# A change to a kernel

A Trainium2 kernel in raw Bass. Each change is traced through the code before it is run; then its result is given, and at the end why.

## The inputs

The reference program's inputs, by name, type and shape:

~~~text
x: float32 [2, 256, 256]
ctx_768: float32 [2, 4096, 192]
mask_BxS_bf1: bool [2, 256]
mask_BxS2_bf1: bool [2, 4096]
L0_xattn_Wq: float32 [256, 256]
L0_xattn_bq: float32 [256]
L0_xattn_Wk: float32 [192, 256]
L0_xattn_bk: float32 [256]
L0_xattn_Wv: float32 [192, 256]
L0_xattn_bv: float32 [256]
L0_xattn_Wo: float32 [256, 256]
L0_xattn_bo: float32 [256]
L0_attn_Uq: float32 [8, 32, 32]
L0_attn_Vq: float32 [8, 32, 32]
L0_attn_bq: float32 [8, 32]
L0_attn_Uk: float32 [8, 32, 32]
L0_attn_Vk: float32 [8, 32, 32]
L0_attn_bk: float32 [8, 32]
L0_attn_Uv: float32 [8, 32, 32]
L0_attn_Vv: float32 [8, 32, 32]
L0_attn_bv: float32 [8, 32]
L0_ffn_gate_w: float32 [16, 256]
L0_ffn_w1: float32 [16, 256, 128]
L0_ffn_w3: float32 [16, 256, 128]
L0_ffn_w2: float32 [16, 128, 256]
L1_xattn_Wq: float32 [256, 128]
L1_xattn_Wk: float32 [192, 128]
L1_xattn_Wv: float32 [192, 256]
L1_xattn_W_film_in: float32 [256, 512]
L1_xattn_b_film_in: float32 [512]
L1_xattn_W_film_out: float32 [256, 512]
L1_xattn_b_film_out: float32 [512]
L1_xattn_g_norm_in: float32 [256]
L1_xattn_b_norm_in: float32 [256]
L1_xattn_g_norm_out: float32 [256]
L1_xattn_b_norm_out: float32 [256]
L1_xattn_g_ffn: float32 [256]
L1_xattn_b_ffn: float32 [256]
L1_xattn_W1: float32 [256, 1024]
L1_xattn_b1: float32 [1024]
L1_xattn_W2: float32 [1024, 256]
L1_xattn_b2: float32 [256]
L1_xattn_log_dt: float32 [256]
L1_xattn_A_re: float32 [256, 64]
L1_xattn_A_im: float32 [256, 64]
L1_xattn_C_re: float32 [256, 64]
L1_xattn_C_im: float32 [256, 64]
L1_xattn_D_skip: float32 [256]
L1_xattn_mod_gate: float32 []
L1_attn_W_Q: float32 [8, 256, 32]
L1_attn_W_K: float32 [8, 256, 32]
L1_attn_W_V: float32 [8, 256, 32]
L1_attn_W_G: float32 [256, 256]
L1_attn_W_O: float32 [256, 256]
L1_attn_gn_weight: float32 [256]
L1_attn_gn_bias: float32 [256]
L1_ffn_W: float32 [32, 256, 256]
L1_ffn_b: float32 [32, 256]
L1_ffn_ids: int32 [8]
L1_ffn_weights: float32 [8]
~~~

## The kernel

This version passes the check below. Parts that the changes do not touch are left out, as marked.

~~~python
import math
import numpy as np
import concourse.bass as bass
from concourse import mybir
F32 = mybir.dt.float32
BF16 = mybir.dt.bfloat16
F32R = mybir.dt.float32r
I32 = mybir.dt.int32
U8 = mybir.dt.uint8
BYTES = {F32: 4, F32R: 4, BF16: 2, I32: 4, U8: 1}
ALU = mybir.AluOpType
ACT = mybir.ActivationFunctionType
AX = mybir.AxisListType
P = 128
D = 256
DC = 192
DCM = DC - P
NB = 2
S = 256
T = NB * S
NT = T // P
S2 = 4096
H0, D0 = 16, 16
BLK = 512
NBB = S2 // BLK
NBLK = NB * NBB
NH = NB * H0
NCH = S2 // P
VW = D0 + 1
NSTK = 3
STACK = ((0, 0, 0), (D0, 1, 0), (2 * D0 + 1, 0, 1))
# ... lines 32 to 37 left out
    def up(self, ins, by=1):
        self.n += by
        return ins.then_inc(self.sem, by)
    def at(self, n):
        return self.sem, self.base + n
class Steps:
    def __init__(self, eng, own):
        self.eng, self.own, self.last = eng, own, None
    def do(self, ins, flag=None):
        flag = flag or self.own
        flag.up(ins)
        self.last = flag
# ... lines 50 to 52 left out
    def then(self, ins, flag=None):
# ... lines 54 to 71 left out
def build(nc, ins, out):
    pe, act, dve, pool, sp = nc.tensor, nc.scalar, nc.vector, nc.gpsimd, nc.sync
    END = nc.sbuf_usable_end // 32 * 32
    marks, flags, idle = [], [], []
    spot = [-(-nc.sbuf_base // 32) * 32]
    def sb(name, shape, dt=F32):
        size = -(-math.prod(shape[1:]) * BYTES[dt] // 32) * 32
        spot[0] += size
        assert spot[0] <= END, (name, spot[0] - END)
        return nc.alloc_sbuf_tensor_at(name, shape, dt, offset=spot[0] - size)
    def phase_begins(at=None):
        marks.append(spot[0])
        spot[0] = spot[0] if at is None else at
# ... lines 85 to 87 left out
        spot[0] = marks.pop()
        idle.extend((f.sem, f.base + f.n) for f in flags.pop())
    def flag(name):
        f = Flag(*idle.pop(0)) if idle else Flag(nc.alloc_semaphore(name), 0)
        flags[-1].append(f)
        return f
# ... lines 94 to 97 left out
    def row(name):
        return ins[name].rearrange("(a n) -> a n", a=1)
    def halves(name):
        return ins[name].rearrange("(k p) n -> p k n", p=P)
    phase_begins()
    bank = nc.alloc_psum_tensor("bank", [P, 8, 512], F32)
    ident = sb("ident", [P, P])
# ... lines 105 to 108 left out
    xn = sb("xn", [P, NT, D])
    xT = sb("xT", [P, 2, T])
# ... lines 111 to 116 left out
    turned, xT_made = flag("turned"), flag("xT_made")
    proj_made, x_added = flag("proj_made"), flag("x_added")
    vec = Steps(dve, flag("vec"))
# ... lines 120 to 129 left out
        ident_made.up(pool.affine_select(out=ident[:, :], in_=ident[:, :], compare_op=ALU.not_equal, fill=1.0,
                                         base=0, pattern=[[-1, P]], channel_multiplier=1))
# ... lines 132 to 152 left out
    def turn_tensor(src, banks=(0, 1)):
        for kt in range(2):
            for i in range(NT):
                t = pe.transpose(bank[:, banks[kt], i * P:(i + 1) * P], src(i, kt), ident[:, :])
            turned.up(t)
    def turn_scalar(k, banks=(0, 1)):
        for kt in range(2):
            act.wait_ge(*turned.at(2 * k + kt + 1))
            xT_made.up(act.copy(xT[:, kt, :], bank[:, banks[kt], :]))
    def project_tensor(srcT, w, bias, first_bank):
        for i in range(NT):
            for kt in range(2):
                t = pe.matmul(bank[:, first_bank + i, 0:D], srcT[:, kt, i * P:(i + 1) * P], w[:, kt, :],
                              start=(kt == 0), stop=(kt == 1 and bias is None))
            if bias is not None:
                t = pe.matmul(bank[:, first_bank + i, 0:D], ones[0:1, 0:P], bias, start=False, stop=True)
            proj_made.up(t)
    def add_vector(k, first_bank):
        for i in range(NT):
            dve.wait_ge(*proj_made.at(NT * k + i + 1))
            vec.do(dve.tensor_tensor(x[:, i, :], bank[:, first_bank + i, 0:D], x[:, i, :], ALU.add), x_added)
    def tokens_of(a):
        return lambda i, kt: a[:, i, kt * P:(kt + 1) * P]
    NSTATE, LA, LB = 64, 32, 8
    W2S = 2 * NSTATE
    HALVINGS = 10
    LATER = END - 2 * S2 * 4 - 4 * 4 * DC * 4
    below = spot[0]
    spot[0] = LATER
    Bp = [sb(f"Bp{c}", [P, 4, LB, 32]) for c in "ri"]
    spot[0] = END - 2 * S2 * 4
    Ap = [sb(f"Ap{c}", [P, 4, LA, 32]) for c in "ri"]
    spot[0] = below
# ... lines 186 to 258 left out
    k_parts_d = nc.dram_tensor("k_parts_d", [NB * D, 2, S2], F32).ap()
# ... lines 260 to 269 left out
    def keys_sync():
# ... lines 271 to 278 left out
        for name, at, n in WEIGHTS:
# ... lines 280 to 283 left out
        for n in range(NBLK):
# ... lines 285 to 287 left out
            cols = slice(blk * BLK, (blk + 1) * BLK)
# ... lines 289 to 306 left out
    def keys_scalar():
# ... lines 308 to 328 left out
        for n in range(NBLK):
# ... lines 330 to 341 left out
            if n in (3, 4):
                act.wait_ge(*turned.at(n - 2))
# ... lines 344 to 406 left out
    def keys_tensor():
# ... lines 408 to 416 left out
        def turn_tokens(kt):
            if kt == 0:
                pe.wait_ge(*ln_made.at(4))
            else:
                pe.wait_ge(*xT_made.at(1))
# ... lines 422 to 424 left out
        def queries(mt):
            pe.wait_ge(*wq_in.at(32))
            pe.wait_ge(*xT_made.at(2))
            if mt:
                pe.wait_ge(*q_taken.at(1))
            for kt in range(2):
                t = pe.matmul(bank[:, 7, :], wq[:, kt, mt * P:(mt + 1) * P], xT[:, kt, :], start=(kt == 0), stop=(kt == 1))
# ... lines 432 to 437 left out
        for n in range(NBLK):
# ... lines 439 to 444 left out
            for m, at in ((0, 0), (1, P), (2, 2 * D)):
                if n:
                    pe.wait_ge(*kl_done.at(3 * (n - 1) + m + 1))
                for k, (w, c) in enumerate(products):
                    t = pe.matmul(bank[:, 2 + m, :], w[:, at:at + P], c[:, :], start=(k == 0), stop=(k == 4))
                k_made.up(t)
            for q in range(BLK // P):
# ... lines 452 to 454 left out
                for k, (w, c) in enumerate(products):
# ... lines 456 to 466 left out
    NP_, HALF_P = NH // 2, P // 2
# ... lines 468 to 470 left out
    ks = [sb(f"ks{j}", [P, S2], F32R) for j in range(2)]
    qs = [sb(f"qs{j}", [P, S], F32R) for j in range(3)]
# ... lines 473 to 486 stand in the diff
    key_in = [[flag(f"key_in{j}{q}") for q in range(4)] for j in range(2)]
    query_in = [flag(f"query_in{j}") for j in range(3)]
# ... lines 489 to 495 stand in the diff
        m, u = p + 1 + (j + LEAD) // 16, (j + LEAD) % 16
        return steps_of(m, u) if m < NP_ else [(NP_ - 1, "rows")] * (m == NP_ and u == 0)
    def beside(p, j):
        return ahead(p, j) + [(p - 1, "sums")] * (j == 4 and p > 0)
    passing = [what for u in range(16) for what in steps_of(0, u)]
    passing += [what for u in range(LEAD) for what in steps_of(1, u)]
    for p in range(NP_):
        for j in range(16):
            passing += beside(p, j)
    passing += [(NP_ - 1, "sums")]
    place = {what: at for at, what in enumerate(passing)}
    def powers_pool():
# ... lines 508 to 544 left out
        keep(Ap[0][:, :, 0, :], AR)
        keep(Ap[1][:, :, 0, :], AI)
        keep(Bp[0][:, :, 1, :], a[0][:, :])
        keep(Bp[1][:, :, 1, :], a[1][:, :])
        gps.then(pool.memset(Bp[0][:, :, 0, :], 1.0))
        gps.then(pool.memset(Bp[1][:, :, 0, :], 0.0))
        def square(cur):
            z, y = zz[cur], zz[1 - cur]
            cmul(y[0][:, :], y[1][:, :], z[0][:, :], z[1][:, :], z[0][:, :], z[1][:, :],
                 *(q[:, 0, 0:4, :].rearrange("p a g -> p (a g)") for q in (s1, s2)))
            return 1 - cur
        def extend(pw, m, cur):
            zb = [q[:, :].rearrange("p (q a g) -> p q a g", q=4, a=1).to_broadcast([P, 4, min(m, LA // 4), 32]) for q in zz[cur]]
            for lo in range(0, m, LA // 4):
                n = min(m, LA // 4)
                cmul(pw[0][:, :, m + lo:m + lo + n, :], pw[1][:, :, m + lo:m + lo + n, :],
                     pw[0][:, :, lo:lo + n, :], pw[1][:, :, lo:lo + n, :],
                     zb[0], zb[1], s1[:, :, 0:n, :], s2[:, :, 0:n, :])
        cur = 0
        for m in (2, 4):
            cur = square(cur)
            extend(Bp, m, cur)
        for m in (1, 2, 4, 8, 16):
# ... lines 568 to 573 stand in the diff
                sp.wait_ge(*st_made.at(UNITS * (p - 2)))
            for a in range(2):
                query_in[p % 3].up(sp.dma_start(qs[p % 3][HALF_P * a:HALF_P * a + NROW, :].bitcast(F32),
                                                q_stack_d[2 * p + a]), 16)
# ... lines 578 to 602 stand in the diff
            if u == 0:
                pe.wait_ge(*query_in[p % 3].at(32 * (p // 3 + 1)))
                if p < 2:
                    pe.wait_ge(*kones_in[p].at(32))
            if u % 4 == 0:
                pe.wait_ge(*key_in[p % 2][c // 2].at(96 * (p // 2 + 1)))
            if at >= 2:
                pe.wait_ge(*max_read.at(at - 1))
            for a in range(2):
                rows = slice(HALF_P * a, HALF_P * a + NROW)
                t = pe.matmul(bank[:, 2 * (at % 2) + a, :], qs[p % 3][rows, qt * P:(qt + 1) * P],
                              ks[p % 2][rows, c * 512:(c + 1) * 512], start=True, stop=True)
            max_made.up(t)
        def turn_rows(p):
            at = place[p, "rows"]
            pe.wait_ge(*nmax_made.at(p + 1))
            pe.wait_ge(*max_read.at(at - 1))
            for qt in range(2):
                t = pe.transpose(bank[:, 2 * (at % 2), qt * P:(qt + 1) * P], nmax[:, qt, :], ident[:, :])
            max_made.up(t)
        def add_quarters(p):
            at = place[p, "sums"]
            pe.wait_ge(*oT_copied.at(p + 1))
            pe.wait_ge(*max_read.at(at - 1))
            for a in range(2):
                for qt in range(2):
                    t = pe.matmul(bank[:, 2 * (at % 2), (2 * a + qt) * 32:(2 * a + qt) * 32 + VW],
                                  oT[:, a * S + qt * P:a * S + (qt + 1) * P], fold[:, :], start=True, stop=True)
            max_made.up(t)
        def scores(p, j):
            at = UNITS * p + 2 * j
            if j == 0:
                pe.wait_ge(*max_read.at(place[p, "rows"] + 1))
            if at >= 2:
                pe.wait_ge(*p_made.at(at - 1))
            for c in range(2):
                k0 = (2 * j + c) * P
                for a in range(2):
                    rows = slice(HALF_P * a, HALF_P * a + NROW)
                    t = pe.matmul(bank[:, 4 + (at + a) % 3, c * S:(c + 1) * S], ks[p % 2][rows, k0:k0 + P],
# ... lines 643 to 645 left out
        def weigh(p, g, a):
            at = UNITS * p + 4 * g
            b, h = p // (H0 // 2), 2 * p % H0 + a
# ... lines 649 to 651 left out
            for c in range(4):
                t = pe.matmul(bank[32 * c:32 * c + VW, 7, a * S:(a + 1) * S], V[:, b * NCH + 4 * g + c, h, :],
                              pT[:, (at + 2 * (c // 2) + a) % 8, c % 2 * S:(c % 2 + 1) * S],
                              start=(g == 0 and a == 0), stop=(g == G - 1 and a == 1))
            pv_made.up(t)
# ... lines 657 to 660 left out
                max_step(p, u)
        def weigh_half(step):
# ... lines 663 to 668 stand in the diff
            pass_on(*passing[at])
        for p in range(NP_):
            for j in range(16):
                scores(p, j)
                for what in ahead(p, j):
                    pass_on(*what)
# ... lines 675 to 690 stand in the diff
                                          ones[0:1, :].rearrange("p (a n) -> p a n", a=1).to_broadcast([1, 8, 512])), 16)
        def exps(p, u):
            at = UNITS * p + u
            act.wait_ge(*st_made.at(at + 1))
            if at >= 8:
                act.wait_ge(*pv_made.at(2 * (at // 4 - 2) + 1 + at % 2))
            p_made.up(act.activation(pT[:, at % 8, :], bank[:, 4 + at % 3, :], ACT.Exp))
        def sum_out(p):
            act.wait_ge(*pv_made.at(16 * (p + 1)))
            if p:
                act.wait_ge(*max_made.at(place[p - 1, "sums"] + 1))
            oT_copied.up(act.copy(oT[:, :], bank[:, 7, :]))
        for p in range(NP_):
            for u in range(UNITS):
                exps(p, u)
# ... lines 706 to 712 stand in the diff
            dve.wait_ge(*max_made.at(at + 1))
            b0 = 2 * (at % 2)
            max_read.up(dve.tensor_reduce(rmax[p % 2][:, :, qt, c], bank[:, b0:b0 + 2, :], AX.X, ALU.max))
            if u == 15:
                dve.wait_ge(*max_read.at(at + 1))
                nmax_made.up(dve.tensor_reduce(nmax[:, :, :].rearrange("p t (a m) -> p a t m", a=2)[:, :, :, MAX_ROW],
                                               rmax[p % 2][:, :, :, :], AX.X, ALU.max, negate=True))
        def copy_rows(p):
            at = place[p, "rows"]
            dve.wait_ge(*max_made.at(at + 1))
            for a in range(2):
# ... lines 724 to 741 stand in the diff
            fold_made.up(dve.tensor_copy(fold[32 * q:32 * q + 32, :], ident[0:32, 0:VW]))
        dve.wait_ge(*nmax_zeroed.at(1))
        for p, u in passing:
# ... lines 745 to 759 stand in the diff
    HA, DA = 8, 32
    NU = 2 * NT
# ... lines 762 to 781 left out
    sA = sb("sA", [P, HA, S])
# ... lines 783 to 791 left out
    def low_sync():
# ... lines 793 to 795 left out
        for k, c in enumerate("qk"):
            lowb_in.up(sp.dma_start(lowb[:, k, :], ins["L0_attn_b" + c].rearrange("(m h) d -> (h d) m", m=2)), 16)
        lowb_in.up(sp.dma_start(lowbv[:, 0, :], ins["L0_attn_bv"].rearrange("h d -> (h d)").rearrange("(a n) -> a n", a=1)
                                .to_broadcast([P, D])), 16)
# ... lines 800 to 802 left out
        for k, n in enumerate(("in", "out")):
            film_w_in.up(sp.dma_start(film[:, k, :, :], halves("L1_xattn_W_film_" + n)), 16)
# ... lines 805 to 811 left out
    def low_tensor():
# ... lines 813 to 824 left out
        for m in range(2):
            pe.wait_ge(*xT_made.at(5 + m))
# ... lines 827 to 898 left out
    def low_vector():
# ... lines 900 to 933 left out
        def divide(u):
            i, m = u // 2, u % 2
            dve.wait_ge(*oA_made.at(u + 1))
            o = bank[:, 4 + 2 * m, 0:256].rearrange("p (h d) -> p h d", h=4)
            vec.then(dve.reciprocal(rA[:, :], o[:, :, DA]))
            vec.then(dve.tensor_tensor(oA[:, :, :], o[:, :, 0:DA],
                                       rA[:, :].rearrange("p (h a) -> p h a", a=1).to_broadcast([P, 4, DA]), ALU.mult), oA_read)
            vec.then(dve.tensor_tensor(x[:, i, m * P:(m + 1) * P], x[:, i, m * P:(m + 1) * P],
                                       oA[:, :, :].rearrange("p h d -> p (h d)"), ALU.add))
# ... lines 943 to 968 left out
        flag(n) for n in ("gate_in", "gw_turned", "gwT_made", "lg_made", "nm_made", "prob_made", "gu_made", "gate_done",
                          "hid_done", "y_made", "y_added"))
# ... lines 971 to 984 left out
    def moe_tensor():
        pe.wait_ge(*film_w_in.at(64))
        for kt in range(2):
# ... lines 988 to 993 left out
        for kt in range(2):
# ... lines 995 to 997 left out
        pe.wait_ge(*xT_made.at(8))
# ... lines 999 to 1011 left out
        def up(e):
            j = e % 2
            pe.wait_ge(*w_in[e % 4].at(48 * (e // 4 + 1)))
            if e >= 2:
                pe.wait_ge(*hid_done.at(e - 1))
            for k in range(2):
                for kt in range(2):
                    t = pe.matmul(bank[:, 2 * j + k, :], w13[e % 4][:, k, kt, :], xT[:, kt, :], start=(kt == 0), stop=(kt == 1))
            gu_made.up(t)
# ... lines 1021 to 1107 left out
    H1, D1, KTOP = 4, 32, 32
    MASK_ROW = 3 * D1
    NROW1 = MASK_ROW + 1
    NTL, NGRP = NB * 2 * H1, NB * 2
    xkeep_d = nc.dram_tensor("xkeep_d", [2, P, NT, D], F32).ap()
    K_d = nc.dram_tensor("K_d", [S, D], F32).ap()
# ... lines 1114 to 1119 left out
    K1s = [sb(f"K1s{h}", [P, S2], F32R) for h in range(H1)]
    ahead_top = spot[0]
    spot[0] = ahead_top - H1 * S2 * 4
    tabs = sb("tabs", [P, 4, 2, S])
# ... lines 1124 to 1135 left out
    assert spot[0] <= ahead_top
    spot[0] = ahead_top
    qs1 = sb("qs1", [P, NB * H1, S], F32R)
    total = [sb("total0", [P, S2])]
    work = [sb(f"work{i}", [P, S2]) for i in range(3)]
    prepared = spot[0]
    spot[0] = prepared - S2 * 4
    xt_, xh_, norm_in = sb("xt_", [P, NT, D]), sb("xh_", [P, NT, D]), sb("norm_in", [P, 2, D])
    assert spot[0] <= prepared
    spot[0] = LATER + 2 * 4 * LB * 32 * 4
    wq1, wq3 = sb("wq1", [P, 2, P]), sb("wq3", [P, 2 * H1, 3, D1])
    assert spot[0] <= END - 2 * S2 * 4
    spot[0] = prepared
    k1_in = [[flag(f"k1_in{h}{k}") for k in range(4)] for h in range(H1)]
    wq1_in, norm_in_in, wq3_made, qone_made, q1_made, q1_high, q1_low, xh_made1, x_kept = (flag(n) for n in (
        "wq1_in", "norm_in_in", "wq3_made", "qone_made", "q1_made", "q1_high", "q1_low", "xh_made1", "x_kept"))
    def load_keys1(b, h, k):
        cols = slice(k * 1024, (k + 1) * 1024)
        r = slice(b * P + h * D1, b * P + (h + 1) * D1)
# ... lines 1155 to 1160 stand in the diff
            load_keys1(0, 0, k)
        for k, n in enumerate(("g_norm_in", "b_norm_in")):
            norm_in_in.up(sp.dma_start(norm_in[:, k, :], row("L1_xattn_" + n).to_broadcast([P, D])), 16)
        for h in range(1, H1):
# ... lines 1165 to 1167 left out
        for k, a in enumerate((xt_, xh_)):
            x_kept.up(sp.dma_start(xkeep_d[k], a[:, :, :]), 16)
    def prep_pool():
# ... lines 1171 to 1173 left out
        wq3_made.up(pool.tensor_scalar(wq3[:, :, :, :], wq1[:, :, :].rearrange("p k (h a d) -> p (k h) a d", h=H1, a=1)
                                       .to_broadcast([P, 2 * H1, 3, D1]), 1.0, 0.0, ALU.mult, ALU.add))
        pool.wait_ge(*norm_in_in.at(32))
        pool.wait_ge(*wq3_made.at(1))
        pool.wait_ge(*ln_made.at(4 * 5))
        xh_made1.up(pool.tensor_tensor(xh_[:, :, :], xh_[:, :, :], norm_in[:, 0:1, :].to_broadcast([P, NT, D]), ALU.mult))
# ... lines 1180 to 1185 stand in the diff
        pe.wait_ge(*xT_made.at(10))
        for h in range(H1):
            for kt in range(2):
                t = pe.matmul(bank[0:MASK_ROW, 4 + h, :], wq3[:, kt * H1 + h, :, :].rearrange("p a d -> p (a d)"), xT[:, kt, :],
                              start=(kt == 0), stop=(kt == 1))
            q1_made.up(t)
# ... lines 1192 to 1197 stand in the diff
            q1_high.up(act.activation(qs1[0:MASK_ROW, h:NB * H1:H1, :], bank[0:MASK_ROW, 4 + h, :].rearrange("p (b s) -> p b s", b=NB),
                                      ACT.Identity, scale=1.0 / math.sqrt(D1)))
    def prep_vector():
# ... lines 1201 to 1203 left out
        low = slice(2 * D1, MASK_ROW)
        for h in range(H1):
            dve.wait_ge(*q1_high.at(h + 1))
            q1_low.up(dve.scalar_tensor_tensor(qs1[low, h:NB * H1:H1, :], bank[low, 4 + h, :].rearrange("p (b s) -> p b s", b=NB),
                                               1.0 / math.sqrt(D1), qs1[low, h:NB * H1:H1, :], ALU.mult, ALU.subtract))
# ... lines 1209 to 1211 left out
    NQ = 8
# ... lines 1213 to 1229 left out
    assert spot[0] <= LATER, spot[0] - LATER
    spot[0] = LATER
    cn = [sb(f"cn{j}", [P, 4, DC]) for j in range(NCN)]
# ... lines 1233 to 1239 stand in the diff
    cn_in = [flag(f"cn_in{j}") for j in range(NCN)]
    s_made, s_taken, sel, over_made, over_summed, over_in, exact, picked = (flag(n) for n in (
        "s_made", "s_taken", "sel", "over_made", "over_summed", "over_in", "exact", "picked"))
    lsum_made, ebias_made, added, below_made, e_summed = (flag(n) for n in (
        "lsum_made", "ebias_made", "added", "below_made", "e_summed"))
# ... lines 1245 to 1251 stand in the diff
        return 3 * (t // H1) + t % H1
    LAST = NTL - 1
    LATE = NTL - 2
    def pieces_of(s, k):
        return ([("cut", s - 2, k)] * (2 <= s <= NTL) + [("new", s + 1, k)] * (s + 1 < NTL)
                + [("cut", LAST, k - 1)] * (s == NTL and k > 0))
    order = [("new", 0, k) for k in range(4)]
    for s in range(NTL + 1):
        for k in range(4):
# ... lines 1261 to 1270 stand in the diff
            sp.wait_ge(*K_copied.at(2 * t + 2))
            for q in range(4):
                at = t * P + q * 32
                K_stored.up(sp.dma_start(K_d.rearrange("(a b) d -> b a d", b=LB)[:, :, at:at + 32],
                                         kst[t][32 * q:32 * q + LB, :, :]), 16)
        def load_context(at):
            if at >= NCN:
                sp.wait_ge(*c0_made.at(at - NCN + 1))
            cn_in[at % NCN].up(sp.dma_start(cn[at % NCN][:, :, :],
                                            ctxn_d[at // (2 * NQ)][:, at % NQ * 4:at % NQ * 4 + 4, :]), 16)
        for at in range(NCN):
            load_context(at)
        def after_cut(t):
            sp.wait_ge(*s_made.at(nth["cut", t, 3] + 1))
        at = NCN
        for s in range(6, NTL + 1):
            if s < 6 + H1:
# ... lines 1288 to 1290 left out
            if s == NTL - 1:
                after_cut(LAST - 3)
                for k in range(4):
                    tabs_in.up(sp.dma_start(tabs[:, k, :, :], ins["dft"][k].rearrange("(t p) n -> p t n", p=P)), 16)
            if s == NTL:
                after_cut(LAST - 2)
                film_in.up(sp.dma_start(wvf1[:, :, :], wvf_d[0:P]), 16)
                film_in.up(sp.dma_start(wvf2[:, :, :], wvf_d[P:DC]), 16)
                for k, n in enumerate(("in", "out")):
# ... lines 1300 to 1308 stand in the diff
        ff_in.up(sp.dma_start(W1[:, :, :], halves("L1_xattn_W1")), 16)
        after_cut(LAST)
        film_in.up(sp.dma_start(mgate[:, :], ins["L1_xattn_mod_gate"].rearrange("(a n) -> a n", a=1).to_broadcast([P, 1])), 16)
        sp.wait_ge(*K_stored.at(16 * 8))
        KT_in.up(sp.dma_start(KT[:, :, :], K_d.rearrange("(t p) d -> p t d", p=P)), 16)
        while at < NQ * NGRP:
            load_context(at)
            at += 1
        vecs_in.up(sp.dma_start(xt[:, :, :], xkeep_d[0]), 16)
        for k, n in enumerate(("g_ffn", "b_ffn")):
            ff_in.up(sp.dma_start(gcol[:, k, :], ins["L1_xattn_" + n].rearrange("(k p) -> p k", p=P)), 16)
# ... lines 1320 to 1342 stand in the diff
            q = slice(qt * P, (qt + 1) * P)
            b0 = 2 * (at % 3)
            if what == "new":
                pe.wait_ge(*k1_in[h][k].at(64 * (b + 1)))
            else:
                pe.wait_ge(*below_made.at(4 * t + k + 1))
            if at >= 3:
                pe.wait_ge(*s_taken.at(at - 2))
            for c in range(2):
                keys = slice((2 * k + c) * 512, (2 * k + c + 1) * 512)
                m = pe.matmul(bank[:, b0 + c, :], qs1[0:NROW1, b * H1 + h, q], K1s[h][0:NROW1, keys],
                              start=True, stop=(what == "new"))
                if what == "cut":
                    m = pe.matmul(bank[:, b0 + c, :], minus[:, :], below[:, keys], start=False, stop=True)
            s_made.up(m)
        def sum_over(t):
# ... lines 1359 to 1365 stand in the diff
            if grp < NGRP - 1:
                pe.wait_ge(*added.at(4 * (3 * grp + 2) + n // 2 + 1))
            else:
# ... lines 1369 to 1375 stand in the diff
            total_turned.up(m)
        def weigh_quad(grp, n):
            at = NQ * grp + n
            pe.wait_ge(*aT_made.at(at + 1))
            pe.wait_ge(*cn_in[at % NCN].at(16 * (at // NCN + 1)))
            if n == 0 and grp:
                pe.wait_ge(*c0_copied.at(grp))
            for c in range(4):
                m = pe.matmul(bank[:, 7, grp % 2 * 256:grp % 2 * 256 + DC], aT[at % 2][:, c, :], cn[at % NCN][:, c, :],
                              start=(n == 0 and c == 0), stop=(n == NQ - 1 and c == 3))
            c0_made.up(m)
# ... lines 1387 to 1410 stand in the diff
            if n:
                weigh_quad(NGRP - 1, n - 1)
        weigh_quad(NGRP - 1, NQ - 1)
        for i in range(NT):
            pe.wait_ge(*c0_copied.at(i + 1))
            for k, (lo, n) in enumerate(((0, P), (P, DCM))):
                m = pe.transpose(bank[0:n, 4 + k, i * P:(i + 1) * P], c0[:, i, lo:lo + n], ident[:, :])
                if i == NT - 1:
                    c0_turned.up(m)
    def best_scalar():
        def copy_scores(t, k):
# ... lines 1422 to 1424 left out
            if t % H1 == 0 and t >= 3 * H1:
                act.wait_ge(*total_turned.at(NQ * (t // H1 - 2)))
            if t == 3:
                act.wait_ge(*x_kept.at(32))
            if t % H1 and nth_added(t) > 3:
                act.wait_ge(*added.at(4 * (nth_added(t) - 4) + k + 1))
# ... lines 1431 to 1437 stand in the diff
            act.wait_ge(*e_summed.at(t + 1))
            lsum_made.up(act.activation(lsum[:, j:j + 1], ssum[:, j:j + 1], ACT.Ln, scale=float(H1)))
        def exp_bias(t):
            j = t % 2
            act.wait_ge(*lsum_made.at(t + 1))
            ebias_made.up(act.activation(ebias[:, j:j + 1], lsum[:, j:j + 1], ACT.Identity, bias=ntop[:, j:j + 1], scale=-1.0))
        def mark_below(t, k, n):
            act.wait_ge(*picked.at(t + 1))
            if t:
                act.wait_ge(*s_made.at(nth["cut", t - 1, k + n - 1] + 1))
            part = slice(k * 1024, (k + n) * 1024)
            below_made.up(act.activation(below[:, part], home(t)[:, part], ACT.Relu, bias=steep_thr[:, t % 2:t % 2 + 1],
                                         scale=-STEEP), n)
# ... lines 1451 to 1458 left out
        def copy_quad(grp, n):
            at = NQ * grp + n
            act.wait_ge(*total_turned.at(at + 1))
            if at >= 2:
                act.wait_ge(*c0_made.at(at - 1))
# ... lines 1464 to 1473 stand in the diff
        for s in range(NTL + 1):
            for k in range(4):
                for what, t, piece in pieces_of(s, k):
                    if what == "new":
# ... lines 1478 to 1500 stand in the diff
        for k, n in enumerate((P, DCM)):
            act.wait_ge(*c0_turned.at(k + 1))
            c0T_made.up(act.copy(c0T[k][:, :], bank[0:n, 4 + k, :]))
    def best_vector():
# ... lines 1505 to 1526 left out
        def over_to_sbuf(t):
            dve.wait_ge(*over_summed.at(t + 1))
            over_in.up(dve.tensor_copy(over_i[t % 2][:, :], bank[0:1, 6, 0:1]))
        def settle(t):
            j = t % 2
            dve.wait_ge(*over_in.at(t + 1))
# ... lines 1533 to 1544 left out
            picked.up(dve.tensor_scalar(ntop[:, j:j + 1], top[j][:, 0:1], -1.0, None, ALU.mult))
        def add_late(t, k):
            part = slice(k * 1024, (k + 1) * 1024)
            dve.wait_ge(*s_taken.at(nth["cut", t, k] + 1))
            if t == LATE:
# ... lines 1550 to 1552 left out
            late_added.up(dve.tensor_tensor(total[(NGRP - 1) % 3][:, part], total[(NGRP - 1) % 3][:, part], home(t)[:, part], ALU.add))
        def copy_c0(grp):
            dve.wait_ge(*c0_made.at(NQ * (grp + 1)))
            if grp == 0:
                dve.wait_ge(*tmask_made.at(1))
                dve.wait_ge(*K_stored.at(16 * 8))
            c0_copied.up(dve.tensor_scalar(c0[:, grp, :], bank[:, 7, grp % 2 * 256:grp % 2 * 256 + DC], tmask[:, grp:grp + 1],
                                           None, ALU.mult))
        minus_made.up(dve.tensor_scalar(minus[:, :], identb[:, :], -1.0, None, ALU.mult))
        for s in range(NTL + 1):
# ... lines 1563 to 1571 stand in the diff
            if s == 1:
                dve.wait_ge(*tm_in.at(16))
# ... lines 1574 to 1583 stand in the diff
                continue
            acc = total[t // H1 % 3]
            for k in range(4):
                part = slice(k * 1024, (k + 1) * 1024)
# ... lines 1588 to 1593 left out
    HR, DR = 8, 32
# ... lines 1595 to 1598 left out
    rtab = sb("rtab", [P, 4, 2, S])
# ... lines 1600 to 1610 left out
    def ret_load_sync():
        ids_in.up(sp.dma_start(ids[:, :], row("L1_ffn_ids")), 16)
        ids_in.up(sp.dma_start(wts[:, :], row("L1_ffn_weights").to_broadcast([P, KA])), 16)
# ... lines 1614 to 1618 left out
        for k in range(KA):
# ... lines 1620 to 1622 left out
            wsel_in.up(sp.dma_start(bsel[:, k, :], ins["L1_ffn_b"][bass.ds(a, 1), :].to_broadcast([P, D])), 16)
        for c in "GO":
            ret_in.up(sp.dma_start(wr_[c][:, :, :], halves("L1_attn_W_" + c)), 16)
# ... lines 1626 to 1670 left out
    def film_tensor():
# ... lines 1672 to 1711 left out
        turn_tensor(tokens_of(xh), banks=(2, 3))
        pe.wait_ge(*W1g_made.at(2))
        pe.wait_ge(*ff2_in.at(16))
        pe.wait_ge(*xT_made.at(12))
        def up(m):
            if m >= 2:
                pe.wait_ge(*ffh_made.at(m - 1))
            for kt in range(2):
                t = pe.matmul(bank[:, 2 + m % 2, :], W1g[:, kt, m * P:(m + 1) * P], xT[:, kt, :], start=(kt == 0), stop=(kt == 1))
            ff_up.up(t)
# ... lines 1722 to 1735 left out
        turn_scalar(5, banks=(2, 3))
# ... lines 1737 to 1741 left out
    def film_vector():
# ... lines 1743 to 1757 left out
        for kt in range(2):
# ... lines 1759 to 1796 left out
        dve.wait_ge(*xT_made.at(12))
# ... lines 1798 to 1836 left out
    def ret_tensor():
        for kt in range(2):
# ... lines 1839 to 1843 left out
        pe.wait_ge(*xT_made.at(14))
# ... lines 1845 to 1870 left out
        def weigh(n):
# ... lines 1872 to 1875 left out
            for lo, kt, c in ((0, 0, slice(0, 2)), (P, 1, slice(2, 3))):
                for h in range(4):
                    cols = slice((4 * m + h) * DR, (4 * m + h + 1) * DR)
# ... lines 1879 to 1887 left out
        def turn_batch(src, b, to_bank, done):
            for kt in range(2):
                for t_ in range(2):
                    t = pe.transpose(bank[:, to_bank, (2 * kt + t_) * P:(2 * kt + t_ + 1) * P], src(2 * b + t_, kt), ident[:, :])
            done.up(t)
        def project_batch(w, b, done):
            for i in (2 * b, 2 * b + 1):
                for kt in range(2):
                    t = pe.matmul(bank[:, 4 + i, 0:D], xT[:, kt, i * P:(i + 1) * P], w[:, kt, :], start=(kt == 0), stop=(kt == 1))
                done.up(t)
# ... lines 1898 to 1918 left out
        for kt in range(2):
# ... lines 1920 to 2040 left out
~~~

## The check

Each version is built for the chip and then run in the instruction-level simulator with its race detector on. The run must end, and the outputs must be finite and agree with the reference within bounds. A version can fail by a data race, a semaphore race, a deadlock, NaN or inf, wrong values, a read of memory that it has not written, or a refusal by the build. The simulator fills memory that was never written with NaN and refuses most reads of bytes that still belong to an earlier tile.

## Change 1, to the kernel above

~~~diff
--- before.py
+++ after.py
@@ -473,14 +473,14 @@
     pT = sb("pT", [P, 8, 2 * S])
     rmax = [sb(f"rmax{j}", [P, 2, 2, 8]) for j in range(2)]
     nmax = sb("nmax", [P, 2, P])
-    ao = sb("ao", [P, NP_, 2, 2, D0])
+    sums = sb("sums", [P, NP_, 4, VW])
+    wo, bob = sb("wo", [P, 2, D]), sb("bob", [P, 1, D])
     oT = sb("oT", [P, 2 * S])
     fold = sb("fold", [P, VW])
-    rden = sb("rden", [P, 2, 2])
+    rden = sb("rden", [P, NP_, 4])
     s1, s2 = (sb(n, [P, 4, LA // 4, 32]) for n in ("s1", "s2"))
-    wo = pT[:, 2, :].rearrange("p (k n) -> p k n", k=2)
-    bo = pT[0:1, 3, 0:D]
-    aoc = pT[:, 0:2, :].rearrange("p a (t d) -> p (a t) d", t=2)
+    aoc = s1[:, :, :, :].rearrange("p i a g -> p i (a g)")
+    assert spot[0] <= LATER, spot[0]
     powers_made, fold_made, pv_zeroed, nmax_zeroed = (flag(n) for n in (
         "powers_made", "fold_made", "pv_zeroed", "nmax_zeroed"))
     kones_in = [flag(f"kones_in{j}") for j in range(2)]
@@ -489,7 +489,7 @@
     max_made, max_read, nmax_made = (flag(n) for n in ("max_made", "max_read", "nmax_made"))
     st_made, p_made, pv_made, oT_copied, den_made, o_done = (flag(n) for n in (
         "st_made", "p_made", "pv_made", "oT_copied", "den_made", "o_done"))
-    wo_in, aoc_made = flag("wo_in"), flag("aoc_made")
+    wo_in, aoc_made, x_biased = flag("wo_in"), flag("aoc_made"), flag("x_biased")
     def steps_of(m, u):
         return [(m, u)] + [(m - 1, "rows")] * (u == 0 and m > 0)
     def ahead(p, j):
@@ -568,6 +568,15 @@
             cur = square(cur)
             extend(Ap, m, cur)
         powers_made.up(pool.tensor_scalar(Bp[1][:, :, :, :], Bp[1][:, :, :, :], -1.0, 0.0, ALU.mult, ALU.add))
+        pool.wait_ge(*powers_made.at(1))
+        pool.wait_ge(*wo_in.at(32))
+        x_biased.up(pool.tensor_tensor(x[:, :, :], x[:, :, :], bob[:, :, :].to_broadcast([P, NT, D]), ALU.add))
+    def load_key_parts(queue, p, a, q):
+        cols = slice(q * 1024, (q + 1) * 1024)
+        n = 2 * p + a
+        for r0, kp, qp in STACK:
+            key_in[p % 2][q].up(queue.dma_start(ks[p % 2][HALF_P * a + r0:HALF_P * a + r0 + D0, cols].bitcast(F32),
+                                                k_parts_d[n * D0:(n + 1) * D0, kp, cols]), 16)
     def heads_sync():
         def load_queries(p):
             if p >= 3:
@@ -578,25 +587,21 @@
         def load_keys(p, q):
             if p >= 2:
                 sp.wait_ge(*st_made.at(UNITS * (p - 2) + 8 * (q + 1)))
-            cols = slice(q * 1024, (q + 1) * 1024)
             for a in range(2):
-                n = 2 * p + a
-                for r0, kp, qp in STACK:
-                    key_in[p % 2][q].up(sp.dma_start(ks[p % 2][HALF_P * a + r0:HALF_P * a + r0 + D0, cols].bitcast(F32),
-                                                     k_parts_d[n * D0:(n + 1) * D0, kp, cols]), 16)
+                load_key_parts(sp, p, a, q)
         load_queries(0)
-        for q in range(4):
+        load_key_parts(sp, 0, 0, 0)
+        for q in range(1, 4):
             load_keys(0, q)
         load_queries(1)
         for q in range(4):
             load_keys(1, q)
+        wo_in.up(sp.dma_start(wo[:, :, :], halves("L0_xattn_Wo")), 16)
+        wo_in.up(sp.dma_start(bob[:, 0, :], row("L0_xattn_bo").to_broadcast([P, D])), 16)
         for p in range(2, NP_):
             load_queries(p)
             for q in range(4):
                 load_keys(p, q)
-        sp.wait_ge(*pv_made.at(16 * NP_))
-        wo_in.up(sp.dma_start(wo, halves("L0_xattn_Wo")), 16)
-        wo_in.up(sp.dma_start(bo, row("L0_xattn_bo")), 16)
     def heads_tensor():
         def max_step(p, u):
             at, c, qt = place[p, u], u // 2, u % 2
@@ -663,6 +668,22 @@
             last = step // 2 - 1
             if last >= 0:
                 weigh(last // G, last % G, step % 2)
+        def turn_batch(b):
+            pe.wait_ge(*aoc_made.at(2 * b + 2))
+            for kt in range(2):
+                for qt in range(2):
+                    t = pe.transpose(bank[:, 1, (2 * kt + qt) * P:(2 * kt + qt + 1) * P], aoc[:, 2 * b + qt, kt * P:(kt + 1) * P], ident[:, :])
+            turned.up(t)
+        def project_batch(b):
+            pe.wait_ge(*wo_in.at(32))
+            pe.wait_ge(*xT_made.at(2 + b + 1))
+            if b:
+                pe.wait_ge(*x_added.at(2))
+            for i in (2 * b, 2 * b + 1):
+                for kt in range(2):
+                    t = pe.matmul(bank[:, 3, i % 2 * D:(i % 2 + 1) * D], xT[:, kt, i * P:(i + 1) * P], wo[:, kt, :],
+                                  start=(kt == 0), stop=(kt == 1))
+                proj_made.up(t)
         pe.wait_ge(*fold_made.at(4))
         pe.wait_ge(*pv_zeroed.at(1))
         for at in range(place[1, LEAD - 1] + 1):
@@ -675,16 +696,19 @@
                 if j == 4 and p:
                     add_quarters(p - 1)
                 weigh_half(16 * p + j)
+                if p == NP_ - 1 and j == 6:
+                    turn_batch(0)
+                if p == NP_ - 1 and j == 9:
+                    project_batch(0)
         for step in range(16 * NP_, 16 * NP_ + 2):
             weigh_half(step)
         add_quarters(NP_ - 1)
-        pe.wait_ge(*aoc_made.at(NT))
-        turn_tensor(tokens_of(aoc))
-        pe.wait_ge(*xT_made.at(4))
-        pe.wait_ge(*wo_in.at(32))
-        project_tensor(xT, wo, bo, 2)
+        turn_batch(1)
+        project_batch(1)
     def heads_scalar():
         for j in range(2):
+            if j:
+                load_key_parts(act, 0, 1, 0)
             for a in range(2):
                 r = HALF_P * a + MAX_ROW
                 kones_in[j].up(act.dma_start(ks[j][r:r + 1, :].rearrange("p (a n) -> p a n", a=8).bitcast(F32),
@@ -706,7 +730,8 @@
                 if u == 3 and p:
                     sum_out(p - 1)
         sum_out(NP_ - 1)
-        turn_scalar(1)
+        act.wait_ge(*turned.at(4))
+        xT_made.up(act.copy(xT[:, :, S:2 * S], bank[:, 1, :].rearrange("p (k n) -> p k n", k=2)))
     def heads_vector():
         def max_step(p, u):
             at, c, qt = place[p, u], u // 2, u % 2
@@ -724,18 +749,30 @@
                 r = HALF_P * a + MAX_ROW
                 t = dve.tensor_copy(qs[p % 3][r:r + 1, :], bank[r:r + 1, 2 * (at % 2), 0:S])
             max_read.up(t)
-        def divide(p):
+        def take_sums(p):
             at = place[p, "sums"]
-            o = bank[:, 2 * (at % 2), 0:P].rearrange("p (a t k) -> p a t k", a=2, t=2)
             dve.wait_ge(*max_made.at(at + 1))
-            if p:
-                dve.wait_ge(*max_read.at(place[p - 1, "sums"] + 1))
-            den_made.up(dve.reciprocal(rden[:, :, :], o[:, :, :, D0]))
-            dve.wait_ge(*den_made.at(p + 1))
-            for a in range(2):
-                for qt in range(2):
-                    t = dve.tensor_scalar(ao[:, p, a, qt, :], o[:, a, qt, 0:D0], rden[:, a, qt:qt + 1], None, ALU.mult)
-            max_read.up(t)
+            max_read.up(dve.tensor_copy(sums[:, p, :, :], bank[:, 2 * (at % 2), 0:P].rearrange("p (n k) -> p n k", n=4)[:, :, 0:VW]))
+        def divide(b):
+            pairs = slice(b * H0 // 2, (b + 1) * H0 // 2)
+            dve.wait_ge(*max_read.at(place[pairs.stop - 1, "sums"] + 1))
+            if b == 0:
+                dve.wait_ge(*powers_made.at(1))
+            den_made.up(dve.reciprocal(rden[:, pairs, :], sums[:, pairs, :, D0]))
+            dve.wait_ge(*den_made.at(b + 1))
+            for qt in range(2):
+                aoc_made.up(dve.tensor_tensor(
+                    aoc[:, 2 * b + qt, :].rearrange("p (h a d) -> p h a d", h=H0 // 2, a=2),
+                    sums[:, pairs, qt:4:2, 0:D0],
+                    rden[:, pairs, qt:4:2].rearrange("p h (a d) -> p h a d", d=1).to_broadcast([P, H0 // 2, 2, D0]), ALU.mult))
+        def add_batch(b):
+            if b == 0:
+                dve.wait_ge(*turned.at(3))
+                xT_made.up(dve.tensor_copy(xT[:, :, 0:S], bank[:, 1, :].rearrange("p (k n) -> p k n", k=2)))
+                dve.wait_ge(*x_biased.at(1))
+            for i in (2 * b, 2 * b + 1):
+                dve.wait_ge(*proj_made.at(i + 1))
+                vec.do(dve.tensor_tensor(x[:, i, :], bank[:, 3, i % 2 * D:(i % 2 + 1) * D], x[:, i, :], ALU.add), x_added)
         nmax_zeroed.up(dve.memset(nmax[:, :, :], 0.0))
         pv_zeroed.up(dve.memset(bank[:, 7, :], 0.0))
         for q in range(4):
@@ -745,15 +782,15 @@
             if u == "rows":
                 copy_rows(p)
             elif u == "sums":
-                divide(p)
+                if p == NP_ - 2:
+                    divide(0)
+                take_sums(p)
+                if p == NP_ - 2:
+                    add_batch(0)
             else:
                 max_step(p, u)
-        dve.wait_ge(*max_read.at(len(passing)))
-        for i in range(NT):
-            b, qt = i // 2, i % 2
-            aoc_made.up(dve.tensor_copy(aoc[:, i, :].rearrange("p (h a d) -> p h a d", h=H0 // 2, a=2),
-                                        ao[:, b * H0 // 2:(b + 1) * H0 // 2, :, qt, :]))
-        add_vector(0, 2)
+        divide(1)
+        add_batch(1)
     run(heads_sync, powers_pool, heads_vector, heads_scalar, heads_tensor)
     phase_ends()
     phase_ends()
@@ -1155,6 +1192,21 @@
         for s, part in enumerate((0, 1, 0)):
             k1_in[h][k].up(sp.dma_start(K1s[h][s * D1:(s + 1) * D1, cols].bitcast(F32), k1_parts_d[r, part, cols]), 16)
         k1_in[h][k].up(sp.dma_start(K1s[h][MASK_ROW:NROW1, cols].bitcast(F32), mask_d[b:b + 1, cols]), 16)
+    kst = [a.rearrange("p i d -> p (i d)").rearrange("p (a g) -> p a g", a=LA) for a in (xn[:, :, :], xT[:, :, :])]
+    K_made, K_copied, K_stored = flag("K_made"), flag("K_copied"), flag("K_stored")
+    def kernel_sixteenth(at, k_bank):
+        for i in range(4 * at, 4 * at + 4):
+            hs, g = slice(i // 32 * NSTATE, (i // 32 + 1) * NSTATE), i % 32
+            for c in range(2):
+                for q in range(4):
+                    m = pe.matmul(bank[32 * q:32 * q + LB, k_bank, i % 16 * LA:(i % 16 + 1) * LA],
+                                  Bp[c][hs, q, :, g], Ap[c][hs, q, :, g], start=(c == 0), stop=(c == 1))
+        if at % 4 == 3:
+            K_made.up(m)
+    def copy_kernel(n, k_bank):
+        act.wait_ge(*K_made.at(n + 1))
+        K_copied.up(act.copy(kst[n // 2][:, :, n % 2 * 16:n % 2 * 16 + 16].rearrange("p a g -> p g a"),
+                             bank[:, k_bank, :].rearrange("p (g a) -> p g a", a=LA)))
     def prep_sync():
         wq1_in.up(sp.dma_start(wq1[:, :, :], halves("L1_xattn_Wq")), 16)
         for k in range(4):
@@ -1180,6 +1232,9 @@
         pool.wait_ge(*xh_made1.at(1))
         xh_made1.up(pool.tensor_tensor(xh_[:, :, :], xh_[:, :, :], norm_in[:, 1:2, :].to_broadcast([P, NT, D]), ALU.add))
     def prep_tensor():
+        pe.wait_ge(*powers_made.at(1))
+        for at in range(4):
+            kernel_sixteenth(at, 2)
         pe.wait_ge(*ln_made.at(4 * 4))
         turn_tensor(tokens_of(xt_))
         pe.wait_ge(*wq3_made.at(1))
@@ -1192,6 +1247,7 @@
     def prep_scalar():
         norm_scalar(3)
         turn_scalar(4)
+        copy_kernel(0, 2)
         norm_scalar(4)
         for h in range(H1):
             act.wait_ge(*q1_made.at(h + 1))
@@ -1233,7 +1289,6 @@
     total += [sb(f"total{i}", [P, S2]) for i in (1, 2)]
     aT = [xT[:, j, :].rearrange("p (c q) -> p c q", c=4) for j in range(2)]
     c0 = xn[:, :, 0:DC]
-    kst = [a.rearrange("p i d -> p (i d)").rearrange("p (a g) -> p a g", a=LA) for a in (xn[:, :, :], xT[:, :, :])]
     ctxn_d = ins["ctx_768"].rearrange("b (c p) d -> b p c d", p=P)
     flagged = dve.alloc_register("flagged")
     minus_made = flag("minus_made")
@@ -1245,7 +1300,6 @@
     late_added = flag("late_added")
     total_turned, aT_made, c0_made, c0_copied, tm_in, tmask_made, c0_turned, c0T_made = (flag(n) for n in (
         "total_turned", "aT_made", "c0_made", "c0_copied", "tm_in", "tmask_made", "c0_turned", "c0T_made"))
-    K_made, K_copied, K_stored = flag("K_made"), flag("K_copied"), flag("K_stored")
     def home(t):
         return total[t // H1 % 3] if t % H1 == 0 else work[(3 * (t // H1) + t % H1 - 1) % 3]
     def nth_added(t):
@@ -1261,10 +1315,15 @@
             order += pieces_of(s, k)
     order += [("cut", LAST, 3)]
     nth = {what: at for at, what in enumerate(order)}
-    def quads(s):
-        grp, k = (s - 6) // H1, (s - 6) % H1
-        return [(grp, n) for n in ((0, 1), (2, 3, 4), (5, 6, 7), ())[k]] if s >= 6 and grp < NGRP - 1 else []
-    K_SHARE = (2, 1, 1)
+    quads = {}
+    for grp in range(NGRP - 1):
+        first = 4 * grp + 6
+        spots = [(first + j // 2, j % 2 * 2) for j in range(NQ)]
+        if grp == NGRP - 2:
+            spots = [(first, 0), (first, 2)] + [(first + 1, k) for k in range(4)] + [(first + 2, k) for k in range(2)]
+        for n, (s, k) in enumerate(spots):
+            quads[4 * s + k] = (grp, n)
+    K_FROM, K_BANK = 4, 7
     def best_sync():
         tm_in.up(sp.dma_start(tm8[:, :], ins["mask_BxS_bf1"].rearrange("b (t p) -> p (b t)", p=P)), 16)
         for t in range(2):
@@ -1300,9 +1359,10 @@
                     film_in.up(sp.dma_start(gb[:, k, :], row("L1_xattn_b_film_" + n).to_broadcast([P, 2 * D])), 16)
                 for k, n in enumerate(NAMES):
                     vecs_in.up(sp.dma_start(vecs[:, k, :], row("L1_xattn_" + n).to_broadcast([P, D])), 16)
-            for _ in quads(s):
-                load_context(at)
-                at += 1
+            for k in range(4):
+                if 4 * s + k in quads:
+                    load_context(at)
+                    at += 1
         after_cut(LAST - 1)
         sp.wait_ge(*x_kept.at(32))
         film_in.up(sp.dma_start(xh[:, :, :], xkeep_d[1]), 16)
@@ -1320,23 +1380,6 @@
         ff_in.up(sp.dma_start(b1[:, :], ins["L1_xattn_b1"].rearrange("(k p) -> p k", p=P)), 16)
         ff2_in.up(sp.dma_start(W2[:, :, :], halves("L1_xattn_W2")), 16)
     def best_tensor():
-        made = [0]
-        def kernel_share(n):
-            for at in range(4 * made[0], 4 * (made[0] + n)):
-                if at % 16 == 0:
-                    if at:
-                        pe.wait_ge(*K_copied.at(at // 16))
-                    else:
-                        pe.wait_ge(*powers_made.at(1))
-                        pe.wait_ge(*q1_low.at(H1))
-                hs, g = slice(at // 32 * NSTATE, (at // 32 + 1) * NSTATE), at % 32
-                for c in range(2):
-                    for q in range(4):
-                        m = pe.matmul(bank[32 * q:32 * q + LB, 7, at % 16 * LA:(at % 16 + 1) * LA],
-                                      Bp[c][hs, q, :, g], Ap[c][hs, q, :, g], start=(c == 0), stop=(c == 1))
-                if at % 16 == 15:
-                    K_made.up(m)
-            made[0] += n
         def piece(what, t, k):
             b, qt, h = t // 8, t // H1 % 2, t % H1
             at = nth[what, t, k]
@@ -1359,7 +1402,7 @@
             pe.wait_ge(*over_made.at(t + 1))
             if t:
                 pe.wait_ge(*over_in.at(t))
-            pe.wait_ge(*aT_made.at(sum(len(quads(s)) for s in range(t + 1))))
+            pe.wait_ge(*aT_made.at(total_turned.n))
             over_summed.up(pe.matmul(bank[0:1, 6, 0:1], over[:, :], ones[:, 0:1], start=True, stop=True))
         def turn_quad(grp, n):
             at = NQ * grp + n
@@ -1369,7 +1412,7 @@
                 pe.wait_ge(*late_added.at(4 + n // 2 + 1))
             if at:
                 pe.wait_ge(*aT_made.at(at))
-            pe.wait_ge(*over_in.at(min(NTL, 4 * grp + 6 + (n >= 2) + (n >= 5))))
+            pe.wait_ge(*over_in.at(over_summed.n))
             for c in range(4):
                 k0 = (4 * n + c) * P
                 m = pe.transpose(bank[:, 6, c * P:(c + 1) * P], total[grp % 3][:, k0:k0 + P], ident[:, :])
@@ -1387,24 +1430,28 @@
         pe.wait_ge(*qone_made.at(1))
         pe.wait_ge(*q1_low.at(1))
         for k in range(4):
+            if k == 1:
+                pe.wait_ge(*K_copied.at(1))
             if k == 2:
                 pe.wait_ge(*q1_low.at(H1))
             piece("new", 0, k)
         pe.wait_ge(*minus_made.at(1))
-        for s in range(NTL + 1):
-            for k in range(4):
-                for what in pieces_of(s, k):
-                    piece(*what)
-                if k == 0 and 1 <= s <= NTL:
-                    sum_over(s - 1)
-                if s < len(K_SHARE):
-                    kernel_share(K_SHARE[s])
-                if 1 <= k <= len(quads(s)):
-                    turn_quad(*quads(s)[k - 1])
-                if 2 <= k <= len(quads(s)) + 1:
-                    weigh_quad(*quads(s)[k - 2])
-            if len(quads(s)) == 3:
-                weigh_quad(*quads(s)[2])
+        for g in range(4 * (NTL + 1)):
+            s, k = g // 4, g % 4
+            for what in pieces_of(s, k):
+                piece(*what)
+            if s and k == (s < NTL):
+                sum_over(s - 1)
+            if g < 12:
+                if g % 4 == 0:
+                    pe.wait_ge(*K_copied.at(g // 4 + 1))
+                kernel_sixteenth(K_FROM + g, K_BANK)
+            if g - 1 in quads:
+                weigh_quad(*quads[g - 1])
+            if g in quads and g - 1 in quads:
+                turn_quad(*quads[g])
+            if g + 1 in quads and g not in quads:
+                turn_quad(*quads[g + 1])
         piece("cut", LAST, 3)
         for n in range(NQ):
             turn_quad(NGRP - 1, n)
@@ -1431,7 +1478,6 @@
             s_taken.up(act.copy(home(t)[:, k * 1024:(k + 1) * 1024], bank[:, b0:b0 + 2, :].rearrange("p c n -> p (c n)")))
         def sum_best(t):
             j = t % 2
-            act.wait_ge(*picked.at(t + 1))
             e_summed.up(act.activation(etop[:, :], top[j][:, :], ACT.Exp, bias=ntop[:, j:j + 1], accum_out=ssum[:, j:j + 1]))
         def log_sum(t):
             j = t % 2
@@ -1464,10 +1510,6 @@
             else:
                 act.wait_ge(*K_stored.at(16 * 8))
             aT_made.up(act.copy(xT[:, at % 2, :], bank[:, 6, :]))
-        def copy_kernel(n):
-            act.wait_ge(*K_made.at(n + 1))
-            K_copied.up(act.copy(kst[n // 2][:, :, n % 2 * 16:n % 2 * 16 + 16].rearrange("p a g -> p g a"),
-                                 bank[:, 7, :].rearrange("p (g a) -> p g a", a=LA)))
         act.preload_act_table_set("natural_log_exp_and_others")
         for k in range(4):
             copy_scores(0, k)
@@ -1478,23 +1520,25 @@
                         copy_scores(t, piece)
                     else:
                         exps(t, piece)
-                if 1 <= s <= NTL:
+                if 1 <= s < NTL:
+                    if k % 2:
+                        mark_below(s - 1, k - 1, 2)
+                    if k == 1:
+                        sum_best(s - 1)
+                    if k == 2:
+                        log_sum(s - 1)
+                    if k == 3:
+                        exp_bias(s - 1)
+                if s == NTL:
+                    mark_below(s - 1, k, 1)
                     if k == 0:
                         sum_best(s - 1)
-                    if s == NTL:
-                        mark_below(s - 1, k, 1)
-                    elif k % 2:
-                        mark_below(s - 1, k - 1, 2)
-                    if k == 0:
                         log_sum(s - 1)
-                    if k == (s < NTL):
                         exp_bias(s - 1)
-                if s < len(K_SHARE):
-                    share = sum(4 * n for n in K_SHARE[:s]) + K_SHARE[s] * (k + 1)
-                    if share % 4 == 0:
-                        copy_kernel(share // 4 - 1)
-                if 1 <= k <= len(quads(s)):
-                    copy_quad(*quads(s)[k - 1])
+                if s < 3 and k == 3:
+                    copy_kernel(s + 1, K_BANK)
+                if 4 * s + k in quads:
+                    copy_quad(*quads[4 * s + k])
         exps(LAST, 3)
         for n in range(NQ):
             copy_quad(NGRP - 1, n)
@@ -1563,9 +1607,8 @@
             for k in range(4):
                 if s < NTL:
                     candidates(s, k)
-                if k == 0 and 1 <= s <= NTL:
+                if k == (s < NTL) and 1 <= s <= NTL:
                     over_to_sbuf(s - 1)
-                if k == (s < NTL) and 1 <= s <= NTL:
                     settle(s - 1)
             if s < NTL:
                 rounds(s)
@@ -1574,10 +1617,12 @@
                 tmask_made.up(dve.tensor_copy(tmask[:, :], tm8[:, :]))
             if s >= 9 and (s - 9) % H1 == 0:
                 copy_c0((s - 9) // H1)
-        for t, grp in ((LATE, NGRP - 2), (LAST, NGRP - 1)):
+        for t in (LATE, LAST):
             for k in range(4):
                 add_late(t, k)
-            copy_c0(grp)
+                if (t, k) == (LAST, 0):
+                    copy_c0(NGRP - 2)
+        copy_c0(NGRP - 1)
     def best_pool():
         for t in range(LATE):
             if t % H1 == 0:
~~~

### Trace

1. Hunks in order.
   - Heads buffers: `ao` becomes `sums`; `wo`, `bob` and a larger `rden` get own space; `aoc` aliases `s1`; flag `x_biased` is new.
   - Pool adds `bob` into `x`.
   - `load_key_parts` is shared by SP and ACT; the `wo`/`bob` loads move early.
   - PE gains `turn_batch` (bank 1) and `project_batch` (bank 3), for b=0 inside the last pair.
   - ACT copies only the second half of xT.
   - DVE gets `take_sums`, `divide(b)`, `add_batch(b)`.
   - Prep takes the first quarter of the K kernel into bank 2; `kst` and the K flags move earlier.
   - Best phase: new `quads` schedule, `sum_over` at k=1, `mark_below`/`sum_best`/`log_sum` reordered, `copy_c0` placement changed.

2. Does `aoc` on `s1` collide with the Pool's scratch? `s1` is [128,4,8,32], so 4 x 256 floats, matching [P,4,256]. `divide(0)` does `dve.wait_ge(*powers_made.at(1))`; that increment sits on the final scaling of `Bp[1]`, whose input depends on the last use of the scratch for Bp. `extend(Ap, ...)` runs between; whether `cmul` waits for its own end is in left-out lines. Nothing printed shows a collision.

3. `wo` and `bob`: two DMAs add 16 each; Pool and PE wait `wo_in.at(32)`. `bob` is [P,1,D] broadcast to [P,4,256], an SBUF add, legal on Pool. DVE reads `x` after `x_biased.at(1)`. Closed for both tensors.

4. Key loads: `key_in[0][0]` gets 48 from SP and 48 from ACT, and PE waits only for 96, the full count. The second use, p=2, starts after `st_made`, which follows that wait. The ordering of `k_parts_d` stores before an ACT load lies in left-out lines.

5. Which banks are free when `turn_batch(0)` runs? NP_ is 16, so `passing` holds 256+16+16 = 288 steps. The last two are sums(14) at 286 (bank 0) and sums(15) at 287 (bank 2), given a LEAD above zero. At p=15, j=0, PE waits `max_read.at(place[p, "rows"] + 1)`, which covers every max read of banks 0 to 3. Hence banks 1 and 3 are free at j=6 and j=9.

6. Counts: `turned` was 2, becomes 3 with batch 0 and 4 with batch 1. `xT_made` becomes 3 from DVE and 4 from ACT. ACT's increment waits `turned.at(4)`, behind `project_batch(0)`, which waits `xT_made.at(3)`; the two increments are ordered. Later constants such as `xT_made.at(5 + m)` still fit.

7. Deadlock at the last pair? DVE at sums(14): `divide(0)`, `take_sums(14)`, then waits for turned 3 (PE j=6). It copies xT, then waits for proj_made 1 and 2 (PE j=9). PE at j=6 needs aoc_made 2, already given; at j=9 it needs xT_made 3, given after j=6. ACT does not wait on DVE here. No cycle.

8. Does `project_batch(0)` let DVE into a bank that PE is still writing? For i=0, kt=0 and 1, PE writes `bank[:, 3, 0:256]`, then `proj_made.up(t)` makes proj_made 1. With no wait, PE goes on to i=1 and writes `bank[:, 3, 256:512]` with two more matmuls, then makes 2. DVE, in `add_batch(0)`, does `dve.wait_ge(*proj_made.at(i + 1))`, so for i=0 it needs only 1 and at once reads `bank[:, 3, 0:256]`.

9. Step 8 continued. The columns differ but the bank and all four quadrants are the same. The Trainium skill's PSUM page says a TensorE write and a VectorE read of one bank and quadrant collide even on disjoint columns, and that the guard must be by bank. The later wait `if b: pe.wait_ge(*x_added.at(2))` separates batch 0 from batch 1, not i=0 from i=1. `xT_made`, `wo_in` and `x_biased` are all met before i=0 ends. Nothing orders the i=1 matmuls against the i=0 read.

10. Could timing keep them apart? DVE is idle in `add_batch(0)` waiting on exactly proj_made 1, and PE issues i=1 back to back, so the windows overlap. Batch 1 repeats it with i=2 and i=3. The removed code put each i in its own bank through `first_bank + i`. `weigh_quad` also waits `c0_copied.at(grp)` before writing the other half of bank 7.

11. The same question for `turn_batch`: its four transposes into bank 1 raise `turned` once, after the last. Closed there. `take_sums` reads bank 0 or 2 after `max_made`, which follows all four fold matmuls.

12. `divide(b)`: `sums[:, pairs, qt:4:2, 0:D0]` picks n = 2a+qt, matching `(2 * a + qt) * 32`. `rden` has the same order. Shapes [128,8,2,16] agree. Values hold.

13. K kernel: prep does `at` 0..3 into bank 2 and K_made becomes 1; `copy_kernel(0, 2)` gives K_copied 1. Piece new(0,1) uses banks 2 and 3 and first waits `K_copied.at(1)`. In the best phase g=0..11 does `at` 4..15 in bank 7, waiting K_copied 1, 2, 3 at g=0, 4, 8; the removed `q1_low.at(H1)` wait is covered at k=2 of the first pieces. The last bank 2 readers before prep are in left-out lines.

14. `quads`: group 0 at g=24,26,...,38, turned from g=23; group 2 at 56,58,60..65. At g=61 PE weighs 60 and turns 61; at g=66 it weighs 65. ACT copies at the same g, so each weigh is one slot behind its copy. `sum_over` at g=25 waits aT_made 1, turned at g=23 and copied at g=24. `over_in.at(over_summed.n)` is 5 at g=23 and DVE delivers it at s=5, k=1. No cycle found.

15. `sum_best` lost its `picked` wait, but `mark_below(s - 1, ...)` stands before it on ACT with that wait, in both branches. `copy_c0(2)` follows late add 5 and precedes nothing PE needs earlier than `weigh_quad(3, 0)`. That order holds.

16. One definite fault remains: PE's i=1 write of bank 3 against DVE's i=0 read, met in the heads phase, before the prep and best phases. No semaphore orders the pair on any schedule. If the detector compared only bytes, the remaining printed lines would let it pass. The forecast is a PSUM bank conflict.

Verdict before the run: it fails with a data race (chance of passing: 30 in 100).

### Result

The version failed with a data race.

~~~text
PsumBankConflict: PSUM bank conflict (core 0): DVE READ(bank) and the earlier PE WRITE(bank) both use PSUM bank 3, partitions 0-31, and nothing orders them: the earlier instruction is PE instruction #3310 and engine DVE is only synchronized with PE instructions through #3308.
Prior Instruction I-8406 :  PE Matmult out=[dt.float32@bank_set+1792:[[4096, 128], [1, 256]]] in=[dt.float32@wo_1709_set+256:[[512, 128], [1, 256]], dt.float32@xT_55_set+640:[[1024, 128], [1, 128]]] start_tensor_calc=False stop_tensor_calc=True tile_size=(128, 128) tile_position=(0, 0)  update:S[proj_made]++1
Current Instruction I-3274 : DVE TensorTensor wait:S[proj_made]>=1 out=[dt.float32@x_53_set:[[1024, 128], [1, 256]]] in=[dt.float32@bank_set+1536:[[4096, 128], [1, 256]], dt.float32@x_53_set:[[1024, 128], [1, 256]]] op=AluOpType.add  update:S[x_added]++1
~~~

## Trying a fix

Steps 8 and 9 of the trace found this fault. PE #3310 is the i=1 matmul, output `bank_set+1792` in bank 3. DVE, synchronized through #3308, reads `bank_set+1536` there after `proj_made>=1`. The repair makes DVE wait for both tokens' matmuls; batch 1 needs the same.

~~~diff
--- before.py
+++ after.py
@@ -771,6 +771,6 @@
                 xT_made.up(dve.tensor_copy(xT[:, :, 0:S], bank[:, 1, :].rearrange("p (k n) -> p k n", k=2)))
                 dve.wait_ge(*x_biased.at(1))
+            dve.wait_ge(*proj_made.at(2 * b + 2))
             for i in (2 * b, 2 * b + 1):
-                dve.wait_ge(*proj_made.at(i + 1))
                 vec.do(dve.tensor_tensor(x[:, i, :], bank[:, 3, i % 2 * D:(i % 2 + 1) * D], x[:, i, :], ALU.add), x_added)
         nmax_zeroed.up(dve.memset(nmax[:, :, :], 0.0))
~~~

`proj_made.at(2)` and `proj_made.at(4)` cover every matmul of their batch before DVE reads bank 3. Batch 1 still waits for `x_added.at(2)` and batch 0 does not, so no cycle arises, and the totals of both flags stay as they were. No buffer grows. The remaining risk is a second fault that the first one hid, in the early bank 2 and `xn` use of prep or in the new `quads` order, where left-out lines matter. Chance of passing: 72 in 100.

The patched version passed the check.

The run confirms that the wait before the loop closes the race and that the forecast's worry about a second fault did not come true in the simulator; the patched version was not run on a chip. It cures the fault with no more order than the bank rule needs. It gives up the overlap of DVE's first add with PE's second token. Separate banks for the two tokens could keep that overlap, untested.

## Why change 1 failed

The deciding rule is that PSUM is guarded by bank and partition quadrant, so disjoint columns do not separate PE's write from DVE's read. It comes from the message and from the Trainium skill's PSUM page.

Before the change, `project_tensor(xT, wo, bo, 2)` also gave one increment per token, but `first_bank + i` put each token in its own bank.

A chip would be harmed when the accesses overlap: that page reports `PSUM_COLLISION`, status 1004 and wrong data for a TensorE write against a VectorE read, disjoint columns included (not run here).

The trace in hindsight. Steps 8 and 9 decided it and hold on the unordered pair. Step 9 also has `x_biased` met before i=0 ends, which no printed wait ensures, since PE does not wait on it; the pair is unordered either way.

Recounted: 256 + 16 + 16 = 288 passing steps; `turned` 3 and 4; 48 + 48 = 96 key increments; quads at 24 to 38 in steps of two for group 0, and 56, 58, 60 to 65 for group 2; five `over_summed` increments by g=23.

Steps 2, 4 and 13 rested partly on left-out lines (`cmul`, the `k_parts_d` stores, earlier readers of bank 2), and step 5 on LEAD. The patched version keeps all that code, so its pass answers those doubts for the check only. Step 16's byte-only detector is ruled out by the message.

To carry over. When a change packs results that had separate PSUM banks into halves of one bank, check that every TensorE write to that bank in the partition quadrants being read is ordered against the read, not only the write of the half being read. Either the reader waits for such a write, or the write waits until the read has ended.
